# A change to a kernel

A Trainium2 kernel in Tile for eight cores. Each change is traced through the code before it is run; then its result is given, and at the end why.

## The inputs

From the reference program:

~~~python
kernel_name = 'mk_adaln_d1_jaxref_r8_443441'
~~~

The reference program's inputs, by name, type and shape, before any split over the cores:

~~~text
L0_attn_hidden_states: bfloat16 [8, 512, 128]
L0_attn_Wq: bfloat16 [128, 1024]
L0_attn_Wk: bfloat16 [128, 1024]
L0_attn_Wv: bfloat16 [128, 1024]
L0_attn_Wo: bfloat16 [1024, 128]
L0_attn_rel_bias: bfloat16 [32, 16]
L0_ffn_Wg: bfloat16 [8, 128]
L0_ffn_W1: bfloat16 [8, 352, 128]
L0_ffn_W2: bfloat16 [8, 352, 128]
L0_ffn_W3: bfloat16 [8, 128, 352]
L0_c: bfloat16 [8, 128]
L0_wmod: bfloat16 [128, 768]
~~~

## The kernel

This version passes the check below.

~~~python
import ml_dtypes
import numpy as np
from concourse import mybir
import concourse.bass as bass
F = mybir.dt.float32
FR = mybir.dt.float32r
BF = mybir.dt.bfloat16
U32 = mybir.dt.uint32
A = mybir.AluOpType
AF = mybir.ActivationFunctionType
AX = mybir.AxisListType
S, D, H, DK, E, HID = 512, 128, 16, 64, 8, 352
NB, MAXD = 32, 128
SHIFT = 20.0
NEARW = 474
H0 = (0, 128, 224)
GL = 601
RL = 1023
def input_shard_spec():
    ax = ("core_a", "core_b", "hbm")
    return {"L0_attn_hidden_states": (ax, None, None), "L0_c": (ax, None)}
def _bucket(rp):
    rp = np.asarray(rp)
    nb = NB // 2
    ret = (rp > 0).astype(np.int32) * nb
    a = np.abs(rp)
    me = nb // 2
    f = np.maximum(a, 1).astype(np.float32)
    large = me + (np.log(f / np.float32(me)) / np.float32(np.log(MAXD / me)) * np.float32(nb - me)).astype(np.int32)
    large = np.minimum(large, nb - 1)
    return ret + np.where(a < me, a, large)
def _consts():
    n = np.arange(GL)
    oh = np.zeros((NB, GL), np.float32)
    oh[_bucket(383 - n), n] += 1.0
    oh[15] -= 1.0
    dl = np.zeros((NB, 128), np.float32)
    dl[31] += 1.0
    dl[15] -= 1.0
    rel = np.concatenate([oh, dl], 1)
    sel = np.zeros((E, E, 128), np.float32)
    for e in range(E):
        sel[e, e] = 1.0
    return rel, sel.reshape(E, E * 128), np.eye(128, dtype=np.float32)
EBW = {
    0: {0: (0, 218), 1: (0, 256), 2: (0, 256), 3: None},
    1: {0: None, 1: (0, 90), 2: (0, 218), 3: (0, 256)},
}
def kernel(tc, ins, outs):
    nc = tc.nc
    rel_np, sel_np, eye_np = _consts()
    rel_d = nc.inline_tensor(rel_np.astype(ml_dtypes.bfloat16), name="c_rel")
    eye_d = nc.inline_tensor(eye_np, name="c_eye")
    rel2 = np.zeros((NB, RL), np.float32)
    rel2[_bucket(S - 1 - np.arange(RL)), np.arange(RL)] = 1.0
    rel2_d = nc.inline_tensor(rel2, name="c_rel2")
    bex = nc.dram_tensor("bias_rows", [8, 2, 128, RL - 127], F)
    rscr = nc.dram_tensor("r_scratch", [H, RL], F)
    gscr = nc.dram_tensor("g_scratch", [H, GL], F)
    x_in, c_in = ins["L0_attn_hidden_states"], ins["L0_c"]
    PE, ACT, DVE, POOL = (
        mybir.EngineType.PE,
        mybir.EngineType.Activation,
        mybir.EngineType.DVE,
        mybir.EngineType.Pool,
    )
    with tc.sbuf_pool(name="sb", bufs=1) as sb, tc.sbuf_pool(name="wk", bufs=1) as wk, tc.sbuf_pool(
        name="nz", bufs=2
    ) as nz, tc.sbuf_pool(name="fw", bufs=3) as fw, tc.psum_pool(
        name="ps", bufs=1
    ) as ps, tc.sbuf_pool(name="ebp", bufs=3) as ebp, tc.sbuf_pool(name="pp", bufs=5) as pp:
        SP = mybir.EngineType.SP
        EVERY = {PE, ACT, DVE, POOL, SP}
        pro = tc.manual_schedule(engines=EVERY)
        pro.__enter__()
        c_b = sb.tile([128, 1], BF, name="c_b")
        nc.scalar.dma_start(c_b[:], c_in[0:1, :].rearrange("o d -> d o"))
        x_b = sb.tile([128, 4, 128], BF, name="x_b")
        nc.sync.dma_start(x_b[:].rearrange("p (h c) d -> p h c d", h=2), x_in[0].rearrange("(h p c) d -> p h c d", h=2, c=2))
        wmod_b = sb.tile([128, 768], BF, name="wmod_b")
        nc.scalar.dma_start(wmod_b[:], ins["L0_wmod"][:, :])
        nc.scalar.preload_act_table_set("silu_and_others")
        eye = sb.tile([128, 128], F, name="eye")
        nc.sync.dma_start(eye[:], eye_d[:, :])
        relc = sb.tile([NB, GL + 128], BF, name="relc")
        nc.gpsimd.dma_start(relc[:], rel_d[:, :])
        rb_b = sb.tile([NB, H], BF, name="rb_b")
        nc.gpsimd.dma_start(rb_b[:], ins["L0_attn_rel_bias"][:, :])
        wq = sb.tile([128, 1024], BF, name="wq")
        nc.sync.dma_start(wq[:], ins["L0_attn_Wq"][:, :])
        wkk = sb.tile([128, 1024], BF, name="wkk")
        nc.sync.dma_start(wkk[:], ins["L0_attn_Wk"][:, :])
        wv = sb.tile([128, 1024], FR, name="wv")
        nc.gpsimd.dma_start(wv[:], ins["L0_attn_Wv"][:, :])
        warm = sb.tile([128, S], BF, name="warm")
        nc.vector.memset(warm[:], 0.0)
        shiftc = sb.tile([128, 1], F, name="shiftc")
        nc.vector.memset(shiftc[:], -SHIFT)
        epsc = sb.tile([128, 1], F, name="epsc")
        nc.vector.memset(epsc[:], 1e-5)
        nhalf = sb.tile([128, 2], F, name="nhalf")
        nc.vector.memset(nhalf[:], -0.5)
        addc = sb.tile([128, 4], F, name="addc")
        nc.vector.memset(addc[:, 0:4:2], 0.0)
        nc.vector.memset(addc[:, 1:4:2], 1.0)
        vt = sb.tile([128, 4, 8, 3, 64], FR, name="vt")
        nc.gpsimd.memset(vt[:, :, :, 1, :].bitcast(F), 1.0)
        iot = sb.tile([128, 2, E], F, name="iot")
        for e in range(E):
            nc.gpsimd.memset(iot[:, :, e], float(e))
        modv = sb.tile([128, 4], F, name="modv")
        gB = sb.tile([128, 128], F, name="gB")
        gB0 = sb.tile([128, 128], F, name="gB0")
        clow = sb.tile([128, H], F, name="clow")
        ot = sb.tile([128, 8, S], FR, name="ot")
        x2 = sb.tile([128, 4, 128], F, name="x2")
        def gtile(shape, name, dt=F):
            return ps.tile(shape, dt, name=name, tag="g", bufs=3)
        def htile(h, shape, name):
            return ps.tile(shape, F, name=name, tag="m") if h else gtile(shape, name)
        wps = ps.tile([128, S], F, name="wps", tag="m")
        def warmup(n):
            for _ in range(n):
                nc.tensor.matmul(wps[:], warm[:, 0:128], warm[:], start=True, stop=True)
        def filler(n, t=None):
            t = t or ps.tile([128, S], F, name="fil", tag="m")
            for _ in range(n):
                nc.tensor.matmul(t[:], warm[:, 0:128], warm[:], start=True, stop=True)
        sc = wk.tile([128, 1], F, name="sc")
        nc.scalar.activation(sc[:], c_b[:], AF.Silu)
        nc.scalar.preload_act_table_set("natural_log_exp_and_others")
        scp = wk.tile([128, 2], BF, name="scp")
        nc.vector.tensor_copy(scp[:, 0:1], sc[:])
        st = wk.tile([128, 4, 6], F, name="st")
        mv = wk.tile([128, 4, 2], F, name="mv")
        for c in range(4):
            nc.vector.bn_stats(st[:, c, :], x_b[:, c, :])
        nc.vector.tensor_tensor(scp[:, 1:2], sc[:], scp[:, 0:1], op=A.subtract)
        for c in range(4):
            nc.vector.bn_aggr(mv[:, c, :], st[:, c, :])
        rs = wk.tile([128, 4], F, name="rs")
        nc.scalar.activation(rs[:], mv[:, :, 1], AF.Ln, bias=epsc[:, 0:1])
        rstd = wk.tile([128, 4], F, name="rstd")
        nc.scalar.activation(rstd[:], rs[:], AF.Exp, scale=-0.5)
        rb = wk.tile([NB, H], F, name="rb")
        nc.vector.tensor_copy(rb[:], rb_b[:])
        warmup(9)
        gsb = wk.tile([H, GL], F, name="gsb")
        halves = ((0, 301), (301, GL))
        gps = [gtile([H, 301], "gps") for _ in halves]
        mp = gtile([128, 512], "mp")
        for n, i in enumerate((0, 1, 3, 4)):
            for k in range(2):
                nc.tensor.matmul(
                    mp[:, n : n + 1], wmod_b[:, i * 128 : (i + 1) * 128], scp[:, k : k + 1], start=(k == 0), stop=(k == 1)
                )
        for g, (lo, hi) in zip(gps, halves):
            nc.tensor.matmul(g[:, 0 : hi - lo], rb_b[:], relc[:, lo:hi], start=True, stop=True)
            nc.scalar.activation(gsb[:, lo:hi], g[:, 0 : hi - lo], AF.Exp)
        nc.sync.dma_start(gscr[:, :], gsb[:])
        xh = wk.tile([128, 4, 128], F, name="xh", tag="xh")
        h32 = wk.tile([128, S], F, name="h32", tag="h32")
        hh = sb.tile([128, S], BF, name="hh")
        hl = sb.tile([128, S], BF, name="hl")
        hhr = sb.tile([128, S], BF, name="hhr")
        hlr = sb.tile([128, S], BF, name="hlr")
        hr = sb.tile([128, S], FR, name="hr")
        hTs = []
        for c in range(4):
            nc.vector.tensor_scalar(xh[:, c, :], x_b[:, c, :], mv[:, c, 0:1], rstd[:, c : c + 1], op0=A.subtract, op1=A.mult)
            if c == 1:
                nc.vector.tensor_tensor(modv[:], mp[:, 0:4], addc[:], op=A.add)
            if c % 2 == 0:
                hTs.append(gtile([128, 256], "hT"))
            nc.tensor.transpose(hTs[-1][:, c % 2 * 128 : c % 2 * 128 + 128], xh[:, c, :], eye[:])
        for h in range(2):
            cols = slice(h * 256, h * 256 + 256)
            nc.scalar.activation(
                h32[:, cols].rearrange("d (p c) -> d c p", c=2),
                hTs[h][:].rearrange("d (c p) -> d c p", c=2),
                AF.Identity,
                bias=modv[:, 0:1],
                scale=modv[:, 1:2],
            )
            nc.vector.tensor_copy(hh[:, cols], h32[:, cols])
            nc.vector.tensor_tensor(hl[:, cols], h32[:, cols], hh[:, cols], op=A.subtract)
        warmup(4)
        nc.scalar.copy(hhr[:], hh[:, ::-1])
        nc.vector.tensor_copy(hlr[:], hl[:, ::-1])
        nc.gpsimd.tensor_copy(hr[:], h32[:, ::-1])
        vtc = sb.tile([128, 2, 8, 2, 64], FR, name="vtc")
        def low_table():
            mp2 = htile(1, [128, H], "mp2")
            nc.tensor.matmul(mp2[:], relc[:, GL : GL + 128], rb_b[:], start=True, stop=True)
            nc.scalar.activation(clow[:], mp2[:], AF.Exp)
            for a in range(2):
                nc.gpsimd.tensor_copy(
                    vtc[:, a, :, 1 - a, :],
                    clow[:].rearrange("p (i a) -> p a i", a=2)[:, a, :].unsqueeze(2).to_broadcast([128, 8, 64]),
                )
        gaT = sb.tile([128, 1], F, name="gaT")
        scB = wk.tile([128, 2, 128], BF, name="scB", tag="scB")
        def gate_rows():
            for k in range(2):
                nc.gpsimd.tensor_copy(scB[:, k, :], scp[:, k : k + 1].to_broadcast([128, 128]))
        def gate_vectors():
            mp3 = gtile([128, 129], "mp3")
            for k in range(2):
                nc.tensor.matmul(
                    mp3[:, 0:128], scB[:, k, :], wmod_b[:, 5 * 128 : 6 * 128], start=(k == 0), stop=(k == 1), skip_group_check=True
                )
            for k in range(2):
                nc.tensor.matmul(
                    mp3[:, 128:129], wmod_b[:, 2 * 128 : 3 * 128], scp[:, k : k + 1], start=False, stop=(k == 1), skip_group_check=True
                )
            sg2 = wk.tile([128, 129], F, name="sg2")
            nc.vector.tensor_scalar(sg2[:], mp3[:], 0.0, 2.0, op0=A.is_ge, op1=A.mult)
            gn_ = wk.tile([128, 129], F, name="gn_")
            nc.vector.tensor_scalar(gn_[:], mp3[:], -1.0, 0.25, op0=A.mult, op1=A.max)
            nc.vector.tensor_tensor(gn_[:], gn_[:], mp3[:], op=A.max)
            nc.vector.scalar_tensor_tensor(gB[:], sg2[:, 0:128], -1.0, gn_[:, 0:128], op0=A.add, op1=A.mult)
            nc.vector.scalar_tensor_tensor(gaT[:], sg2[:, 128:129], -1.0, gn_[:, 128:129], op0=A.add, op1=A.mult)
        def load_eb(i):
            t = ebp.tile([128, 2, NEARW], F, name="eb")
            g0 = gscr[2 * i : 2 * i + 2, :]
            nc.sync.dma_start(t[:], bass.AP(tensor=g0.tensor, offset=g0.offset, ap=[[1, 128], [GL, 2], [1, NEARW]]))
            return t
        wo_b = sb.tile([128, 8, 128], BF, name="wo_b")
        wg_b = sb.tile([E, 128], BF, name="wg_b")
        w3t = sb.tile([128, 3, E, 128], BF, name="w3t")
        w1t = sb.tile([128, E * HID], BF, name="w1t")
        w2t = sb.tile([128, E * HID], BF, name="w2t")
        wo_r = sb.tile([128, 8, 128], FR, name="wo_r")
        wgf = wk.tile([E, 128], F, name="wgf")
        sel8 = wk.tile([8, 4, 2, 64], FR, name="sel8", tag="h32")
        zr = wk.tile([8, 2, 64], F, name="zr")
        def late_loads(n):
            if n == 2:
                nc.sync.dma_start(wo_b[:], ins["L0_attn_Wo"].rearrange("(c p) d -> p c d", p=128))
                nc.sync.dma_start(wg_b[:], ins["L0_ffn_Wg"][:, :])
            if n == 4:
                for u, h0 in enumerate(H0):
                    nc.sync.dma_start_transpose(
                        w3t[:, u, :, :].rearrange("p e d -> p (e d)"),
                        ins["L0_ffn_W3"].rearrange("e d h -> (e d) h")[:, h0 : h0 + 128],
                    )
            if n == 6:
                nc.sync.dma_start_transpose(w1t[:, 0 : E * HID], ins["L0_ffn_W1"].rearrange("e h d -> (e h) d"))
            if n == 8:
                nc.sync.dma_start_transpose(w2t[:, 0 : E * HID], ins["L0_ffn_W2"].rearrange("e h d -> (e h) d"))
        def late_prep(n):
            if n == 2:
                gate_rows()
            if n == 3:
                nc.gpsimd.tensor_copy(wgf[:], wg_b[:])
                nc.gpsimd.memset(onec[:], 1.0)
            if n == 6:
                nc.gpsimd.tensor_copy(gB0[:], gB[:])
                nc.gpsimd.memset(gB0[0 : H0[1] + 128 - H0[2], :], 0.0)
            if n == 12:
                for a in range(2):
                    nc.gpsimd.tensor_copy(
                        sel8[:, :, a, :], eye[0:8, a * 4 : a * 4 + 4].unsqueeze(2).to_broadcast([8, 4, 64])
                    )
            if n == 8:
                nc.gpsimd.tensor_copy(wo_r[:, 0:4, :], wo_b[:, 0:4, :])
            if n == 9:
                nc.gpsimd.tensor_copy(wo_r[:, 4:8, :], wo_b[:, 4:8, :])
        qk_hi = sb.tile([128, 8, 2, S], BF, name="qk_hi")
        qk_lo = sb.tile([128, 8, 2, S], BF, name="qk_lo")
        NQ = S // 2
        def proj_qk(i):
            for m, (w, hs_) in enumerate(((wq, (hh, hl)), (wkk, (hhr, hlr)))):
                pj = gtile([128, S], "prj") if i else psa.tile([128, S], F, name="prj0", tag="sp", bufs=2)
                for n in range(2):
                    nc.tensor.matmul(pj[:], w[:, i * 128 : (i + 1) * 128], hs_[n][:], start=(n == 0), stop=(n == 1))
                nc.scalar.copy(qk_hi[:, i, m, :], pj[:])
                nc.vector.tensor_tensor(qk_lo[:, i, m, :], pj[:], qk_hi[:, i, m, :], op=A.subtract)
        def proj_v(j, half):
            pj = htile(j == 3 and half == 0, [128, S], "prv")
            rev = slice((3 - j) * 128, (4 - j) * 128)
            nc.tensor.matmul(pj[:], hr[:, rev], wv[:, half * 512 : (half + 1) * 512], start=True, stop=True)
            srcv = pj[:].rearrange("p (h u d) -> p h u d", u=2, d=64)
            dst = vt[:, j, half * 4 : half * 4 + 4, 0:3:2, :]
            if j % 2:
                nc.vector.tensor_copy(dst, srcv)
            else:
                nc.scalar.copy(dst, srcv)
            if j == 3:
                hs_ = slice(half * 4, half * 4 + 4)
                for a in range(2):
                    nc.gpsimd.tensor_tensor(
                        vtc[:, a, hs_, a, :],
                        vt[:, 3, hs_, 2 * a, :].bitcast(F),
                        clow[:].rearrange("p (i a) -> p a i", a=2)[:, a, hs_].unsqueeze(2).to_broadcast([128, 4, 64]),
                        op=A.mult,
                    )
        Ps, pvt, ozt = {}, {}, {}
        later = []
        JU = {0: ((0, 1), (2, 3)), 1: ((1, 2), (3, 0))}
        def scores(s, u):
            h, i = s
            q0 = h * NQ
            sp = psa.tile([128, 2, 2, NQ], F, name="sp", tag="sp", bufs=2)
            P = pp.tile([128, 2, 2, NQ], FR, name="P")
            for g, j in enumerate(JU[h][u]):
                for n, (kk, qq) in enumerate(((qk_hi, qk_hi), (qk_lo, qk_hi), (qk_hi, qk_lo))):
                    for a in range(2):
                        r = slice(a * 64, a * 64 + 64)
                        nc.tensor.matmul(
                            sp[:, a, g, :],
                            kk[r, i, 1, (3 - j) * 128 : (4 - j) * 128],
                            qq[r, i, 0, q0 : q0 + NQ],
                            start=(n == 0 and g == 0),
                            stop=(n == 2),
                            skip_group_check=True,
                        )
            nc.scalar.activation(P[:], sp[:], AF.Exp, bias=shiftc[:, 0:1], scale=0.25)
            for g, j in enumerate(JU[h][u]):
                if EBW[h][j]:
                    w = EBW[h][j][1]
                    m0 = q0 - 128 * j + 256
                    args = (P[:, :, g, 0:w], P[:, :, g, 0:w].bitcast(F), ebs[s][:, :, m0 : m0 + w])
                    if (h, j) in ((0, 1), (1, 3)) or (s, j) == ((1, 7), 2):
                        later.append((u, args))
                    else:
                        nc.gpsimd.tensor_tensor(*args, op=A.mult)
            Ps[s, u] = P
        def late_mults(us=(0, 1)):
            for u, args in later:
                if u in us:
                    nc.vector.tensor_tensor(*args, op=A.mult)
            later[:] = [x for x in later if x[0] not in us]
        def pv(s):
            h, i = s
            t = gtile([128, 2, NQ], "pv") if s == SL[15] else ps.tile([128, 2, NQ], F, name="pv", tag="m")
            for u in range(2):
                P = Ps.pop((s, u))
                for g, j in enumerate(JU[h][u]):
                    for a in range(2):
                        nc.tensor.matmul(
                            t[:, a, :],
                            (vtc[:, a, i, :, :] if (h, j) == (0, 3) else vt[:, j, i, a : a + 2, :]).rearrange("p u d -> p (u d)"),
                            P[:, a, g, :],
                            start=(u == 0 and g == 0 and a == 0),
                            stop=(u == 1 and g == 1),
                            skip_group_check=True,
                        )
            pvt[s] = t
        def slot_no(s):
            return s[0] * 8 + s[1]
        def evac(s):
            t = pvt.pop(s)
            k = slot_no(s)
            if k % 2 == 0:
                ozt[k // 2] = nz.tile([128, 2, 2, NQ], F, name="oz", bufs=2)
            oz = ozt[k // 2]
            if k == 15:
                nc.scalar.copy(oz[:, k % 2], t[:])
            else:
                nc.vector.tensor_copy(oz[:, k % 2], t[:])
            for dst in ("zr", "zc") if k >= 14 else ("zc",):
                for a in range(2):
                    z = 64 - a * 64
                    row = oz[z : z + 1, k % 2, a, :].rearrange("o (x y) -> o x y", x=4)
                    if dst == "zr":
                        nc.sync.dma_start(zr[a * 4 : a * 4 + 4, k - 14, :], row)
                    else:
                        nc.sync.dma_start(zc[k * 8 + a * 4 : k * 8 + a * 4 + 4, :], row)
        zris = []
        def recip(k):
            if not zris:
                zris.append(wk.tile([8, 2, 64], FR, name="zri", tag="scB"))
            zri = zris[0]
            with nc.allow_low_precision(reason="fp32r matmul operand"):
                nc.vector.reciprocal(zri[:, k - 14, :], zr[:, k - 14, :])
        def spread(k):
            rz = ps.tile([128, 4, NQ // 4], F, name="rz", tag="m")
            for x in range(4):
                nc.tensor.matmul(
                    rz[:, x, :],
                    sel8[:, x, :, :].rearrange("p a d -> p (a d)"),
                    zris[0][:, k - 14, :],
                    start=(x == 0),
                    stop=True,
                    skip_group_check=True,
                )
            inv = rz[:].rearrange("p x y -> p (x y)")
            if k == 15:
                norm_scale(k, inv)
            else:
                rs14 = nz.tile([128, 2, NQ], F, name="lnz", bufs=2)
                nc.scalar.copy(rs14[:, 0, :], inv)
                norm_scale(k, rs14[:, 0, :], nc.gpsimd)
        def norm_scale(k, rz, eng=None):
            h, i = SL[k]
            oz = ozt[k // 2]
            for a in range(2):
                r = slice(a * 64, a * 64 + 64)
                (eng or nc.vector).tensor_tensor(
                    ot[r, i, h * NQ : (h + 1) * NQ].rearrange("k (c p) -> k p c", c=2),
                    oz[r, k % 2, a, :].rearrange("k (p c) -> k p c", c=2),
                    rz[r, :].rearrange("k (p c) -> k p c", c=2),
                    op=A.mult,
                )
        lnzs = {}
        def norm_ln(k):
            oz = ozt[k // 2]
            lnz = nz.tile([128, 2, NQ], F, name="lnz", bufs=2)
            for a in range(2):
                o, z = a * 64, 64 - a * 64
                nc.scalar.activation(lnz[o : o + 64, :, :], oz[z : z + 64, :, a, :], AF.Ln)
            lnzs[k] = lnz
        def norm_exp(k):
            nc.scalar.activation(lnzs[k][:], lnzs[k][:], AF.Exp, scale=-1.0)
        def norm_pair_scale(k):
            for j in range(2):
                norm_scale(k + j, lnzs[k][:, j, :])
        zc = sb.tile([128, NQ // 4], F, name="zc")
        okz = sb.tile([128, 1], F, name="okz")
        okb = sb.tile([H, 1], F, name="okb")
        onec = sb.tile([128, 1], F, name="onec")
        flag = sb.tile([1, 1], mybir.dt.int32, name="flag")
        def in_range(ok, src, lo, hi, shape, name, tag):
            g1 = wk.tile(shape, F, name=name, tag=tag)
            nc.vector.tensor_scalar(g1[:], src[:], lo, None, op0=A.is_ge)
            nc.vector.scalar_tensor_tensor(g1[:], src[:], hi, g1[:], op0=A.is_le, op1=A.mult)
            nc.vector.tensor_reduce(ok[:], g1[:], axis=AX.X, op=A.min)
        def bias_check():
            in_range(okb, gsb, float(np.exp(-30.0)), float(np.exp(30.0)), [H, GL], "gbs", "xh")
        def z_check():
            in_range(okz, zc, 2.0**-60, 2.0**60, [128, NQ // 4], "gzs", "gzs")
        def z_count():
            t = htile(1, [1, 1], "cnt")
            nc.tensor.matmul(t[:], okz[:], onec[:], start=True, stop=False)
            nc.tensor.matmul(t[:], okb[:], onec[0:H, :], start=False, stop=True)
            nc.vector.tensor_scalar(flag[:], t[:], 128.0 + H - 0.5, None, op0=A.is_lt)
        aos = {}
        def wo_part(h, lo, hi):
            if lo == 0:
                aos[h] = gtile([128, NQ], "ao")
            ao = aos[h]
            for i in range(lo, hi):
                nc.tensor.matmul(ao[:], wo_r[:, i, :], ot[:, i, h * NQ : (h + 1) * NQ], start=(i == 0), stop=(i == 7))
        def wo_done(h):
            ao = aos[h]
            aoT = nz.tile([128, NQ], F, name="tmp", tag="tmp")
            if h:
                nc.scalar.activation(aoT[:], ao[:], AF.Identity, scale=gaT[:, 0:1])
            else:
                nc.vector.tensor_scalar(aoT[:], ao[:], gaT[:, 0:1], None, op0=A.mult)
            aos[h] = aoT
        def wo_mm(h):
            wo_part(h, 0, 8)
            wo_done(h)
        h2f = sb.tile([128, S], F, name="h2f")
        h2b = sb.tile([128, S], BF, name="h2b")
        wgT = wk.tile([128, E], F, name="wgT")
        def wg_prep():
            t = gtile([128, E], "wgp")
            nc.tensor.transpose(t[:], wgf[:], eye[0:E, 0:E])
            nc.vector.tensor_copy(wgT[:], t[:])
        xh2s, lns = {}, {}
        wts = sb.tile([128, 4, E], F, name="wts")
        def ln2_a(h):
            aoT = aos.pop(h)
            cs = slice(2 * h, 2 * h + 2)
            at = htile(h, [128, 2, 128], "at")
            for c in range(2):
                nc.tensor.transpose(at[:, c, :], aoT[:, c * 128 : (c + 1) * 128], eye[:])
            nc.vector.tensor_tensor(x2[:, cs, :], at[:], x_b[:, cs, :], op=A.add)
            st = nz.tile([128, 2, 6], F, name="st2")
            for c in range(2):
                nc.vector.bn_stats(st[:, c, :], x2[:, 2 * h + c, :])
            lns[h] = st
        def ln2_s(h):
            st = lns[h]
            mv = nz.tile([128, 2, 2], F, name="mv2")
            for c in range(2):
                nc.vector.bn_aggr(mv[:, c, :], st[:, c, :])
            rs = nz.tile([128, 2], F, name="rs2")
            nc.vector.tensor_scalar(rs[:], mv[:, :, 1], 1e-5, None, op0=A.add)
            rstd = nz.tile([128, 2], F, name="rstd2")
            lns[h] = (mv, rs, rstd)
        def ln2_r(h, act=False):
            mv, rs, rstd = lns[h]
            if act:
                nc.scalar.activation(rs[:], rs[:], AF.Ln)
                nc.scalar.activation(rstd[:], rs[:], AF.Exp, scale=-0.5)
            else:
                nc.gpsimd.tensor_tensor(rstd[:], rs[:], nhalf[:], op=A.pow)
        def ln2_x(h):
            mv, rs, rstd = lns.pop(h)
            xh2 = nz.tile([128, 2, 128], F, name="xh2", bufs=1)
            for c in range(2):
                nc.vector.tensor_scalar(
                    xh2[:, c, :], x2[:, 2 * h + c, :], mv[:, c, 0:1], rstd[:, c : c + 1], op0=A.subtract, op1=A.mult
                )
            xh2s[h] = xh2
        def ln2_b(h):
            xh2 = xh2s.pop(h)
            t = htile(h, [128, NQ], "hT2")
            for c in range(2):
                nc.tensor.transpose(t[:, c * 128 : (c + 1) * 128], xh2[:, c, :], eye[:])
            hs_ = slice(h * NQ, (h + 1) * NQ)
            if h:
                nc.scalar.activation(h2f[:, hs_], t[:], AF.Identity, bias=modv[:, 2:3], scale=modv[:, 3:4])
            else:
                nc.vector.tensor_scalar(h2f[:, hs_], t[:], modv[:, 3:4], modv[:, 2:3], op0=A.mult, op1=A.add)
            (nc.gpsimd if h else nc.vector).tensor_copy(h2b[:, hs_], h2f[:, hs_])
        rts, rbs = {}, {}
        def router_a(h):
            t = gtile([128, 2, E], "scp2")
            for c in range(2):
                nc.tensor.matmul(
                    t[:, c, :], h2f[:, h * NQ + c * 128 : h * NQ + (c + 1) * 128], wgT[:], start=True, stop=True
                )
            rts[h] = t
        def router_b(h):
            t = rts.pop(h)
            scs = nz.tile([128, 2, E], F, name="scs")
            nc.vector.tensor_copy(scs[:], t[:])
            m8 = nz.tile([128, 2, 8], F, name="m8")
            i8 = nz.tile([128, 2, 8], U32, name="i8")
            for c in range(2):
                nc.vector.max(m8[:, c, :], scs[:, c, :])
            for c in range(2):
                nc.vector.max_index(i8[:, c, :], m8[:, c, :], scs[:, c, :])
            rbs[h] = (scs, i8)
        def router_c(h):
            scs, i8 = rbs.pop(h)
            idf = nz.tile([128, 2, 2], F, name="idf")
            nc.gpsimd.tensor_copy(idf[:], i8[:, :, 0:2])
            mk0 = nz.tile([128, 2, E], F, name="mk0")
            mk1 = nz.tile([128, 2, E], F, name="mk1")
            nc.vector.tensor_tensor(mk0[:], iot[:], idf[:, :, 0:1].to_broadcast([128, 2, E]), op=A.is_equal)
            nc.vector.tensor_tensor(mk1[:], iot[:], idf[:, :, 1:2].to_broadcast([128, 2, E]), op=A.is_equal)
            mk = nz.tile([128, 2, E], F, name="mk")
            nc.gpsimd.tensor_tensor(mk[:], mk0[:], mk1[:], op=A.add)
            nc.gpsimd.tensor_tensor(wts[:, 2 * h : 2 * h + 2, :], mk[:], scs[:], op=A.mult)
        chunks = [(e, u, h0) for e in range(E) for u, h0 in enumerate(H0)]
        sgs, acts, ys = {}, {}, {}
        def gate(h, k):
            fine = (h, k) == (1, 11)
            gt = pf.tile([128, 2, NQ], F, name="gt", tag="gt", bufs=2)
            for n in range(2):
                e, u, h0 = chunks[2 * k + n]
                col = e * HID + h0
                nc.tensor.matmul(
                    gt[:, n, :], w1t[:, col : col + 128], h2b[:, h * NQ : (h + 1) * NQ], start=True, stop=True, skip_group_check=True
                )
            sg = fw.tile([128, 2, NQ], BF, name="sg")
            for n in range(2) if fine else ():
                nc.scalar.activation(sg[:, n, :], gt[:, n, :], AF.Silu)
            if not fine:
                nc.scalar.activation(sg[:], gt[:], AF.Silu)
            sgs[h, k] = sg
        def upm(h, k):
            ut = pf.tile([128, 2, NQ], F, name="ut", tag="ut", bufs=2)
            for n in range(2):
                e, u, h0 = chunks[2 * k + n]
                col = e * HID + h0
                nc.tensor.matmul(
                    ut[:, n, :], w2t[:, col : col + 128], h2b[:, h * NQ : (h + 1) * NQ], start=True, stop=True, skip_group_check=True
                )
            act = fw.tile([128, 2, NQ], BF, name="act")
            sg = sgs.pop((h, k))
            if (h, k) == (1, 11):
                for n in range(2):
                    nc.vector.tensor_tensor(act[:, n, :], ut[:, n, :], sg[:, n, :], op=A.mult)
            else:
                nc.vector.tensor_tensor(act[:], ut[:], sg[:], op=A.mult)
            acts[h, k] = act
        def ymm(h, k):
            act = acts.pop((h, k))
            for n in range(2):
                e, u, h0 = chunks[2 * k + n]
                if u == 0:
                    ys[h] = gtile([128, 2, 128], "y")
                y = ys[h]
                for c in range(2):
                    nc.tensor.matmul(
                        y[:, c, :],
                        act[:, n, c * 128 : (c + 1) * 128],
                        w3t[:, u, e, :],
                        start=(u == 0 and c == 0),
                        stop=(u == 2),
                        skip_group_check=True,
                    )
                if u == 2:
                    combine(h, e, y)
        def combine(h, e, y):
            wt = wts[:, 2 * h : 2 * h + 2, :]
            xs = x2[:, 2 * h : 2 * h + 2, :]
            if e >= E - 2 or (h == 1 and e == 3):
                for c in range(2):
                    nc.vector.scalar_tensor_tensor(
                        mine[:, h, c, :] if e == E - 1 else xs[:, c, :],
                        y[:, c, :],
                        wt[:, c, e : e + 1],
                        xs[:, c, :],
                        op0=A.mult,
                        op1=A.add,
                    )
            else:
                yw = fw.tile([128, 2, 128], F, name="yw")
                for c in range(2):
                    nc.scalar.activation(yw[:, c, :], y[:, c, :], AF.Identity, scale=wt[:, c, e : e + 1])
                nc.gpsimd.tensor_tensor(xs, xs, yw[:], op=A.add)
        def w3_group(u):
            w = w3t[:, u, :, :]
            g = gB0 if u == 2 else gB
            nc.vector.tensor_tensor(w, w, g[:].unsqueeze(1).to_broadcast([128, E, 128]), op=A.mult)
        def slow_attention():
            rt = pp.tile([128, 2, 2, NQ], FR, name="P")
            oh2 = rt[0:NB, :, :, :].rearrange("p a b c -> p (a b c)").bitcast(F)[:, 0:RL]
            nc.sync.dma_start(oh2, rel2_d[:, :])
            gt2 = pp.tile([128, 2, 2, NQ], FR, name="P")
            tb = gt2[0:H, :, :, :].rearrange("p a b c -> p (a b c)").bitcast(F)[:, 0:RL]
            for lo, hi in ((0, 512), (512, RL)):
                t = gtile([H, 512], "rtab")
                nc.tensor.matmul(t[:, 0 : hi - lo], rb[:], oh2[:, lo:hi], start=True, stop=True)
                nc.vector.tensor_copy(tb[:, lo:hi], t[:, 0 : hi - lo])
            nc.sync.dma_start(rscr[:, :], tb)
            r0 = rscr[0:1, :]
            nc.sync.dma_start(
                bex.rearrange("i a p n -> p (i a) n"),
                bass.AP(tensor=r0.tensor, offset=r0.offset, ap=[[1, 128], [RL, H], [1, RL - 127]]),
            )
            with tc.For_i(0, 8, 1) as i:
                vs_t = pp.tile([128, 4, 1, 3, 64], FR, name="P")
                nc.vector.tensor_copy(vs_t[:], vt[:, :, bass.ds(i, 1), :, :].bitcast(F))
                qs_t = pp.tile([128, 2, 1, 2, S], BF, name="P")
                nc.vector.tensor_copy(qs_t[:, 0], qk_hi[:, bass.ds(i, 1), :, :])
                nc.vector.tensor_copy(qs_t[:, 1], qk_lo[:, bass.ds(i, 1), :, :])
                for a in range(2):
                    for c in range(4):
                        slow_block(i, a, c, vs_t, qs_t)
        def slow_block(i, a, c, vs_t, qs_t):
            r = slice(a * 64, a * 64 + 64)
            bt = pp.tile([128, 2, 2, NQ], FR, name="P")
            bias = bt[:, 0, :, :].rearrange("p a b -> p (a b)").bitcast(F)
            sc_t = bt[:, 1, :, :].rearrange("p a b -> p (a b)").bitcast(F)
            pt_t = pp.tile([128, 2, 2, NQ], FR, name="P")
            pT = pt_t[:, 0, :, :].rearrange("p a b -> p (a b)")
            d = bass.ds(i, 1)
            nc.sync.dma_start(bias, bex[d, a, :, 128 * c : 128 * c + S].rearrange("o p n -> (o p) n"))
            t = gtile([128, S], "ssc")
            for n, (kk, qq) in enumerate(((0, 0), (1, 0), (0, 1))):
                nc.tensor.matmul(
                    t[:],
                    qs_t[r, qq, 0, 0, c * 128 : (c + 1) * 128],
                    qs_t[r, kk, 0, 1, :],
                    start=(n == 0),
                    stop=(n == 2),
                )
            nc.vector.scalar_tensor_tensor(sc_t, t[:], 0.25, bias, op0=A.mult, op1=A.add)
            mx = nz.tile([128, 4], F, name="smx")
            nc.vector.tensor_reduce(mx[:, 0:1], sc_t, axis=AX.X, op=A.max)
            nc.vector.tensor_scalar(mx[:, 1:2], mx[:, 0:1], -1.0, None, op0=A.mult)
            nc.scalar.activation(bias, sc_t, AF.Exp, bias=mx[:, 1:2])
            nc.vector.tensor_reduce(mx[:, 2:3], bias, axis=AX.X, op=A.add)
            nc.vector.reciprocal(mx[:, 3:4], mx[:, 2:3])
            nc.vector.tensor_scalar(bias, bias, mx[:, 3:4], None, op0=A.mult)
            tt = gtile([128, 4, 128], "spt")
            for n in range(4):
                nc.tensor.transpose(tt[:, n, :], bias[:, n * 128 : (n + 1) * 128], eye[:])
            nc.vector.tensor_copy(pT, tt[:].rearrange("p a b -> p (a b)"))
            o = gtile([128, 128], "spo")
            for n in range(4):
                nc.tensor.matmul(
                    o[:],
                    vs_t[:, 3 - n, 0, a : a + 2, :].rearrange("p u d -> p (u d)"),
                    pT[:, n * 128 : (n + 1) * 128],
                    start=(n == 0),
                    stop=(n == 3),
                )
            h, lo = c // 2, (c % 2) * 64
            nc.vector.tensor_copy(
                ot[r, d, h * NQ : (h + 1) * NQ].rearrange("k o (c p) -> k (o p) c", c=2)[:, lo : lo + 64, :],
                o[r, :].rearrange("k (p c) -> k p c", c=2),
            )
        mine = sb.tile([128, 2, 2, 128], BF, name="mine")
        def ffn_step(h, k):
            if k + 2 < 12:
                gate(h, k + 2)
                upm(h, k + 2)
            elif (h, k) == (0, 10):
                gate(1, 0)
                upm(1, 0)
            ymm(h, k)
        def slow_ffn():
            with tc.For_i(0, E, 1) as e:
                y = gtile([128, 2, 128], "sy")
                for u, h0 in enumerate(H0):
                    t = pf.tile([128, 2, NQ], F, name="sgt", tag="gt", bufs=2)
                    for n, w in enumerate((w1t, w2t)):
                        nc.tensor.matmul(
                            t[:, n, :],
                            w[:, bass.ds(e * HID + h0, 128)],
                            h2b[:, 0:NQ],
                            start=True,
                            stop=True,
                            skip_group_check=True,
                        )
                    sg = pp.tile([128, 2, NQ], BF, name="P")
                    nc.scalar.activation(sg[:, 0, :], t[:, 0, :], AF.Silu)
                    act = pp.tile([128, 2, NQ], BF, name="P")
                    nc.vector.tensor_tensor(act[:, 0, :], t[:, 1, :], sg[:, 0, :], op=A.mult)
                    for c in range(2):
                        nc.tensor.matmul(
                            y[:, c, :],
                            act[:, 0, c * 128 : (c + 1) * 128],
                            w3t[:, u, bass.ds(e, 1), :].rearrange("p o n -> p (o n)"),
                            start=(u == 0 and c == 0),
                            stop=(u == 2),
                            skip_group_check=True,
                        )
                for c in range(2):
                    nc.vector.scalar_tensor_tensor(
                        x2[:, c, :], y[:, c, :], wts[:, c, bass.ds(e, 1)], x2[:, c, :], op0=A.mult, op1=A.add
                    )
            nc.vector.tensor_copy(mine[:, 0, :, :], x2[:, 0:2, :])
            for k in range(1):
                sg = pp.tile([128, 2, NQ], BF, name="P")
                for n, w in enumerate((w1t, w2t)):
                    t = pf.tile([128, 2, NQ], F, name="sgt", tag="gt", bufs=2)
                    for j in range(2):
                        e, u, h0 = chunks[2 * k + j]
                        nc.tensor.matmul(
                            t[:, j, :], w[:, e * HID + h0 : e * HID + h0 + 128], h2b[:, NQ:], start=True, stop=True, skip_group_check=True
                        )
                    if n == 0:
                        nc.scalar.activation(sg[:], t[:], AF.Silu)
                    else:
                        nc.vector.tensor_tensor(acts[1, k][:], t[:], sg[:], op=A.mult)
        every = [sb.tile([128, 8, 256], BF, name=f"every{h}") for h in range(2)]
        def exchange(h, parts):
            w = 128 // parts
            rows = [slice(i * w, (i + 1) * w) for i in range(parts)]
            with tc.collective(
                replica_groups=[list(range(8))], shared_outs=[every[h][r] for r in rows], sems=parts
            ) as cc:
                for r, recv in zip(rows, cc.sems):
                    cc.remote_dma_broadcast_einops(
                        every[h][r],
                        mine[r, h, :, :].rearrange("p c d -> p (c d)"),
                        remote_sem=recv,
                        repeat="R p f -> S p R f",
                    )
                for n, (r, recv) in enumerate(zip(rows, cc.sems)):
                    cc.wait_inc(recv, 16, acquire=[every[h][r]])
                    (nc.scalar if n % 2 else nc.sync).dma_start(
                        outs[0][:, h * NQ + 2 * r.start : h * NQ + 2 * r.stop, :].rearrange(
                            "r (p c) d -> p r (c d)", c=2
                        ),
                        every[h][r],
                    )
        pro.__exit__(None, None, None)
        SL = [(h, i) for h in range(2) for i in range(8)]
        psa_cm = tc.psum_pool(name="psa", bufs=1)
        psa = psa_cm.__enter__()
        ebs = {}
        dums = wk.tile([128, 1], F, name="dums")
        with tc.manual_schedule(engines={PE, ACT, POOL, SP}):
            ebs[0, 0] = load_eb(0)
            ebs[0, 1] = load_eb(1)
            proj_qk(0)
            low_table()
            for j in range(4):
                proj_v(j, 0)
            proj_qk(1)
            dve = tc.manual_schedule(engines={DVE})
            dve.__enter__()
            for n in range(16):
                s = SL[n]
                if n + 2 < 16:
                    ebs[SL[n + 2]] = load_eb(SL[n + 2][1])
                late_loads(n)
                if n == 15:
                    norm_ln(12)
                    norm_exp(12)
                scores(s, 0)
                scores(s, 1)
                if n == 15:
                    nc.scalar.activation(dums[:], shiftc[:], AF.Silu)
                if n < 6:
                    proj_qk(n + 2)
                if 1 <= n < 5:
                    proj_v(n - 1, 1)
                if n >= 1:
                    pv(SL[n - 1])
                    if n == 15:
                        router_a(0)
                        filler(6, gtile([128, S], "fil"))
                    evac(SL[n - 1])
                    if n == 15:
                        late_mults((0,))
                        router_b(0)
                        late_mults()
                        router_c(0)
                late_prep(n)
                late_mults()
                if n == 14:
                    ln2_b(0)
                if 3 <= n < 14 and n % 2:
                    norm_ln(n - 3)
                if 4 <= n < 15 and n % 2 == 0:
                    norm_exp(n - 4)
                    norm_pair_scale(n - 4)
                if n == 2:
                    bias_check()
                if n == 5:
                    gate_vectors()
                if n in (7, 10, 11):
                    w3_group((7, 10, 11).index(n))
                if n == 9:
                    wg_prep()
                if n == 11:
                    wo_mm(0)
                if n == 12:
                    ln2_a(0)
                    ln2_s(0)
                if n == 13:
                    ln2_r(0, True)
                    ln2_x(0)
            psa_cm.__exit__(None, None, None)
            pf_cm = tc.psum_pool(name="pf", bufs=1)
            pf = pf_cm.__enter__()
            for m in range(2):
                gate(0, m)
            pv(SL[15])
            for m in range(2):
                upm(0, m)
            recip(14)
            evac(SL[15])
            for j in range(2):
                norm_scale(12 + j, lnzs[12][:, j, :], nc.gpsimd)
            for k in range(12):
                if k == 2:
                    recip(15)
                ffn_step(0, k)
                if k == 0:
                    wo_part(1, 0, 4)
                if k == 1:
                    spread(14)
                if k == 2:
                    wo_part(1, 4, 6)
                    spread(15)
                if k == 4:
                    wo_part(1, 6, 8)
                    wo_done(1)
                if k == 5:
                    ln2_a(1)
                    ln2_s(1)
                    ln2_r(1)
                if k == 6:
                    filler(1)
                    ln2_x(1)
                if k == 7:
                    filler(1)
                    ln2_b(1)
                if k == 8:
                    z_check()
                if k == 10:
                    z_count()
            filler(4, gtile([128, S], "fil"))
            unsafe = nc.values_load(flag[0:1, 0:1], min_val=0, max_val=1)
            dve.__exit__(None, None, None)
            with tc.If(unsafe > 0):
                slow_attention()
                for h in range(2):
                    wo_mm(h)
                    ln2_a(h)
                    ln2_s(h)
                    ln2_r(h)
                    ln2_x(h)
                    ln2_b(h)
                router_a(0)
                router_b(0)
                router_c(0)
                nc.scalar.preload_act_table_set("silu_and_others")
                slow_ffn()
            exchange(0, 1)
            with tc.manual_schedule(engines={DVE}):
                gate(1, 1)
                router_a(1)
                router_b(1)
                upm(1, 1)
                router_c(1)
                for k in range(12):
                    ffn_step(1, k)
            exchange(1, 4)
        pf_cm.__exit__(None, None, None)
~~~

## The check

Each version is built for the chip and then run in the instruction-level simulator with its race detector on. The run must end, and the outputs must be finite and agree with the reference within bounds. A version can fail by a data race, a semaphore race, a deadlock, NaN or inf, wrong values, a read of memory that it has not written, or a refusal by the build. The simulator fills memory that was never written with NaN and refuses most reads of bytes that still belong to an earlier tile. Tile gives a tile its slot at its first write; tiles of one tag take their slots in the order in which the code first writes them, while other ready work may be reordered; a deadlock over slots is found when the kernel is built. The race detector takes semaphore waits and drains, with what follows from them, as order. Queue order serves between TensorE's matmuls and transposes, except in the row-tile case below; on another engine it does not order a compute instruction's write after an earlier compute instruction's read, whatever the distance. It also counts as data races, when nothing orders them, two engines on one PSUM bank and 32-partition quadrant, reads included; two matmuls from different row tiles of one tiling mode into one bank and quadrant; and two Pool instructions in which different Q7 cores both read or both write the same 16 partitions, the cores being counted from each operand's start partition. A wait on an engine's compute instruction covers its earlier compute instructions. Most reads of SBUF or PSUM bytes last written under another tensor's name are refused, padding included.

## Change 1, to the kernel above

~~~diff
--- before.py
+++ after.py
@@ -91,7 +91,6 @@
         wkk = sb.tile([128, 1024], BF, name="wkk")
         nc.sync.dma_start(wkk[:], ins["L0_attn_Wk"][:, :])
         wv = sb.tile([128, 1024], FR, name="wv")
-        nc.gpsimd.dma_start(wv[:], ins["L0_attn_Wv"][:, :])
         warm = sb.tile([128, S], BF, name="warm")
         nc.vector.memset(warm[:], 0.0)
         shiftc = sb.tile([128, 1], F, name="shiftc")
@@ -104,10 +103,7 @@
         nc.vector.memset(addc[:, 0:4:2], 0.0)
         nc.vector.memset(addc[:, 1:4:2], 1.0)
         vt = sb.tile([128, 4, 8, 3, 64], FR, name="vt")
-        nc.gpsimd.memset(vt[:, :, :, 1, :].bitcast(F), 1.0)
         iot = sb.tile([128, 2, E], F, name="iot")
-        for e in range(E):
-            nc.gpsimd.memset(iot[:, :, e], float(e))
         modv = sb.tile([128, 4], F, name="modv")
         gB = sb.tile([128, 128], F, name="gB")
         gB0 = sb.tile([128, 128], F, name="gB0")
@@ -133,60 +129,78 @@
         nc.vector.tensor_copy(scp[:, 0:1], sc[:])
         st = wk.tile([128, 4, 6], F, name="st")
         mv = wk.tile([128, 4, 2], F, name="mv")
-        for c in range(4):
-            nc.vector.bn_stats(st[:, c, :], x_b[:, c, :])
-        nc.vector.tensor_tensor(scp[:, 1:2], sc[:], scp[:, 0:1], op=A.subtract)
-        for c in range(4):
-            nc.vector.bn_aggr(mv[:, c, :], st[:, c, :])
-        rs = wk.tile([128, 4], F, name="rs")
-        nc.scalar.activation(rs[:], mv[:, :, 1], AF.Ln, bias=epsc[:, 0:1])
         rstd = wk.tile([128, 4], F, name="rstd")
-        nc.scalar.activation(rstd[:], rs[:], AF.Exp, scale=-0.5)
+        xh = wk.tile([128, 4, 128], F, name="xh", tag="xh")
+        def norm1(h, lo=False):
+            for c in (2 * h, 2 * h + 1):
+                nc.vector.bn_stats(st[:, c, :], x_b[:, c, :])
+            if lo:
+                nc.vector.tensor_tensor(scp[:, 1:2], sc[:], scp[:, 0:1], op=A.subtract)
+            for c in (2 * h, 2 * h + 1):
+                nc.vector.bn_aggr(mv[:, c, :], st[:, c, :])
+            cs = slice(2 * h, 2 * h + 2)
+            nc.gpsimd.tensor_scalar(rstd[:, cs], mv[:, cs, 1], 1e-5, None, op0=A.add)
+            nc.gpsimd.tensor_tensor(rstd[:, cs], rstd[:, cs], nhalf[:], op=A.pow)
+        def apply1(h):
+            for c in (2 * h, 2 * h + 1):
+                nc.vector.tensor_scalar(
+                    xh[:, c, :], x_b[:, c, :], mv[:, c, 0:1], rstd[:, c : c + 1], op0=A.subtract, op1=A.mult
+                )
         rb = wk.tile([NB, H], F, name="rb")
-        nc.vector.tensor_copy(rb[:], rb_b[:])
         warmup(9)
         gsb = wk.tile([H, GL], F, name="gsb")
         halves = ((0, 301), (301, GL))
-        gps = [gtile([H, 301], "gps") for _ in halves]
         mp = gtile([128, 512], "mp")
-        for n, i in enumerate((0, 1, 3, 4)):
-            for k in range(2):
-                nc.tensor.matmul(
-                    mp[:, n : n + 1], wmod_b[:, i * 128 : (i + 1) * 128], scp[:, k : k + 1], start=(k == 0), stop=(k == 1)
-                )
-        for g, (lo, hi) in zip(gps, halves):
-            nc.tensor.matmul(g[:, 0 : hi - lo], rb_b[:], relc[:, lo:hi], start=True, stop=True)
-            nc.scalar.activation(gsb[:, lo:hi], g[:, 0 : hi - lo], AF.Exp)
-        nc.sync.dma_start(gscr[:, :], gsb[:])
-        xh = wk.tile([128, 4, 128], F, name="xh", tag="xh")
         h32 = wk.tile([128, S], F, name="h32", tag="h32")
         hh = sb.tile([128, S], BF, name="hh")
         hl = sb.tile([128, S], BF, name="hl")
         hhr = sb.tile([128, S], BF, name="hhr")
         hlr = sb.tile([128, S], BF, name="hlr")
         hr = sb.tile([128, S], FR, name="hr")
-        hTs = []
-        for c in range(4):
-            nc.vector.tensor_scalar(xh[:, c, :], x_b[:, c, :], mv[:, c, 0:1], rstd[:, c : c + 1], op0=A.subtract, op1=A.mult)
-            if c == 1:
-                nc.vector.tensor_tensor(modv[:], mp[:, 0:4], addc[:], op=A.add)
-            if c % 2 == 0:
-                hTs.append(gtile([128, 256], "hT"))
-            nc.tensor.transpose(hTs[-1][:, c % 2 * 128 : c % 2 * 128 + 128], xh[:, c, :], eye[:])
+        norm1(0, True)
+        apply1(0)
+        for n, i in enumerate((0, 1, 3, 4)):
+            for k in range(2):
+                nc.tensor.matmul(
+                    mp[:, n : n + 1], wmod_b[:, i * 128 : (i + 1) * 128], scp[:, k : k + 1], start=(k == 0), stop=(k == 1)
+                )
+        norm1(1)
+        nc.vector.tensor_tensor(modv[:], mp[:, 0:4], addc[:], op=A.add)
+        apply1(1)
         for h in range(2):
+            hT = gtile([128, 256], "hT")
+            for c in range(2):
+                nc.tensor.transpose(hT[:, c * 128 : c * 128 + 128], xh[:, 2 * h + c, :], eye[:])
+            if h == 0:
+                lo, hi = halves[0]
+                g = gtile([H, 301], "gps")
+            else:
+                lo, hi = halves[1]
+                g = wps[0:H, 0:301]
+            nc.tensor.matmul(g[:, 0 : hi - lo], rb_b[:], relc[:, lo:hi], start=True, stop=True)
+            nc.scalar.activation(gsb[:, lo:hi], g[:, 0 : hi - lo], AF.Exp)
             cols = slice(h * 256, h * 256 + 256)
             nc.scalar.activation(
                 h32[:, cols].rearrange("d (p c) -> d c p", c=2),
-                hTs[h][:].rearrange("d (c p) -> d c p", c=2),
+                hT[:].rearrange("d (c p) -> d c p", c=2),
                 AF.Identity,
                 bias=modv[:, 0:1],
                 scale=modv[:, 1:2],
             )
+        nc.sync.dma_start(gscr[:, :], gsb[:])
+        nc.gpsimd.memset(vt[:, :, :, 1, :].bitcast(F), 1.0)
+        for e in range(E):
+            nc.gpsimd.memset(iot[:, :, e], float(e))
+        for n in range(2):
+            nc.gpsimd.dma_start(wv[:, n * 512 : n * 512 + 512], ins["L0_attn_Wv"][:, n * 512 : n * 512 + 512])
+        for h in range(2):
+            cols = slice(h * 256, h * 256 + 256)
             nc.vector.tensor_copy(hh[:, cols], h32[:, cols])
             nc.vector.tensor_tensor(hl[:, cols], h32[:, cols], hh[:, cols], op=A.subtract)
         warmup(4)
         nc.scalar.copy(hhr[:], hh[:, ::-1])
         nc.vector.tensor_copy(hlr[:], hl[:, ::-1])
+        nc.vector.tensor_copy(rb[:], rb_b[:])
         nc.gpsimd.tensor_copy(hr[:], h32[:, ::-1])
         vtc = sb.tile([128, 2, 8, 2, 64], FR, name="vtc")
         def low_table():
~~~

### Trace

1. The diff in order.
 - The `wv` load leaves its early place on the Pool queue.
 - The `vt` ones memset and the eight `iot` memsets leave their early places.
 - The ACT Ln/Exp for `rstd`, tile `rs` and the two loops over `c` go. `norm1(h)` and `apply1(h)` come in, with Pool `tensor_scalar` and `pow` on `rstd[:, cs]`.
 - `rb` is copied later. The two `gps` tiles (tag "g", 3 slots) become one "g" tile plus a view of `wps` (tag "m", 1 slot).
 - The `mp` matmuls move after `apply1(0)`, and `modv` moves between `norm1(1)` and `apply1(1)`.
 - `hTs` becomes `hT`, one per trip. The `gscr` store, memsets and a `wv` load in two column halves follow.

2. `wv`: trips n=0,1 write columns 0:512 and 512:1024 of a [128,1024] tile from the same columns of `L0_attn_Wv`. Every byte is written under `wv`. The float32r destination makes these casting DMAs. The Trainium skill's DMA page ties a cast to the GpSimd path, and `nc.gpsimd.dma_start` is that path. The first reader is `proj_v(0, 0)`, in the next section and reading `wv[:, 0:512]`; it is traced after both loads.

3. `vt` and `iot`: is anything read before its memset? `vt[:, :, :, 1, :]` is read by `pv`, the outer planes are written by `proj_v`, and `iot` is read by `router_c`. All come after the prologue, so the moved memsets are still traced first and the tracked dependence remains.

4. `norm1(0, True)`: DVE writes `st` for c=0,1, then `scp[:, 1:2]`, then `mv` for c=0,1. Pool reads `mv[:, 0:2, 1]`, shape [128,2], and writes `rstd[:, 0:2]`, [128,2]. `nhalf` is [128,2], set by `nc.vector.memset(nhalf[:], -0.5)` above. `pow` gives (var+1e-5)^-0.5, equal to exp(-0.5·ln(var+eps)), so the value is the same. All operands are SBUF fp32, so the ban on Pool touching PSUM is not met. `epsc` is now written and never read, which leaves no read open.

5. Is the Pool pair a race? The second instruction reads what the first wrote, and writes it in place. Both start at partition 0, so core k serves partitions 16k to 16k+15 in each; no core reads another's partitions. The read-after-write is within one tile, and Tile tracks it and emits the wait. The in-place form gives each element its own address. For h=1 the columns are 2:4, disjoint from the columns 0 and 1 that `apply1(0)` reads on DVE.

6. Queue orders for a cycle, since the prologue holds all five engines to code order.
 - DVE: stats 0,1; `scp` low; aggr 0,1; `apply1(0)`; stats and aggr 2,3; `modv`; `apply1(1)`; then `hh`, `hl`, `hlr`, `rb`.
 - Pool: two DMAs; rstd pair 0; rstd pair 1; memsets; `wv`; `hr`.
 - PE: nine warm-ups; eight `mp` matmuls; two transposes; gps 0; two transposes; gps 1; four warm-ups.
 - ACT: Silu; Exp half 0; Identity 0; Exp half 1; Identity 1; `hhr`.
 `apply1(0)` waits on Pool pair 0, which waits on DVE aggr 0,1 ahead of it. `modv` waits on PE `mp`, which waits only on warm-ups, `wmod_b` and `scp`. Transposes 0 wait on `apply1(0)`; Identity 0 waits on transposes 0 and `modv`. Each arrow points to earlier work.

7. Tag "g", 3 slots, in order of first write: `mp`, `hT` 0, `gps`, `hT` 1. The fourth needs a free slot. The last reader of `mp` is `modv`, traced before the h loop and dependent on nothing after `mp`. So `hT` 1 gets its slot without a cycle. Later "g" tiles follow the release of `hT` and `gps`, whose readers are ACT instructions already listed.

8. The `wps` view: `g = wps[0:H, 0:301]` is [16,301] in a one-bank tile of 512 fp32. Trip h=1 has lo, hi = 301, 601, width 300, so the matmul writes and the Exp reads `g[:, 0:300]`, exactly equal. Slicing a view again is what `tb[:, lo:hi]` does in `slow_attention`. The bytes read were last written under `wps`, by that matmul with start=True, which overwrites the warm-up zeros.

9. Bank conflict on `wps`: `warmup(9)` writes before, `warmup(4)` after the Exp read. The later warm-ups write [128,512], overlapping the read, so Tile makes PE wait for ACT. Is the K=32 matmul a row-tile clash with the K=128 warm-ups? The warm-ups span all rows and are a different tiling mode, so the check's case of two row tiles of one mode does not arise; queue order serves there. Next on tag "m" is `mp2` in `low_table`, first written after the last `wps` write.

10. `gps` on trip h=0: width 301, columns 0:301 of `gsb`; trip h=1 fills 301:601. Together they fill 601 columns before `gscr` is stored. `load_eb` reads `gscr` after that store in trace order. `bias_check` reads `gsb` fully written.

11. `mp`: is `scp[:, 1:2]` ready? `norm1(0, True)` writes it before the matmuls in code. The four column groups run one after another in the bank; each start clears bits but not data, and each pair closes before the next start. `modv` reads only columns 0:4, all written.

12. `hT` trips: transposes use `xh[:, 2*h + c]`, so h=0 takes 0,1 and h=1 takes 2,3, written by `apply1(0)` and `apply1(1)`. `h32` columns are 0:256 and 256:512, both done before the second h loop makes `hh` and `hl` and before `hhr`, `hlr` and `hr` read in reverse.

13. Names: `rs`, `gps` and `hTs` have no later use; `ln2_s` and `ln2_a` make their own `rs` and `st`. `rb` is read only in `slow_attention`, after its moved copy. ACT after the preload runs Exp, Identity and Copy; exp is in the named set, and the skill puts identity and copy in every set. Tag "xh" passes to `gbs` after the transposes.

14. Weighing: no slot cycle, unwritten read or unordered access was found. The riskiest new access is the Exp read of the `wps` view between two warm-up batches, closed by the tracked overlap on one tile. Second is the Pool pow in place, closed by equal start partitions and the tracked dependence. A pass is forecast.

Verdict before the run: it passes the check (chance of passing: 89 in 100).

### Result

The version passed the check.

## Why change 1 passed

A near version deadlocked:

~~~text
concourse.bass_interp.DeadlockException: Deadlock detected!
Tile gps_227 (needed by I-228, InstMatmult from kernel.py::187) is waiting for a slot of tag 'm' of pool 'ps' (bufs=1); all of that tag's slots are held by wps_165.
If the tiles on a line above must be live at the same time, raise bufs= for their tag or give some of them another tag.
Core 0, ins I-229, InstActivation from kernel.py::188 deadlocked waiting for instruction I-228, InstMatmult from kernel.py::187 to complete in instruction I-229
Core 0, ins I-230, InstActivation from kernel.py::190 deadlocked waiting for instruction I-229, InstActivation from kernel.py::188 to start in instruction I-230
[cut]
~~~

From that version to this one (the hunks that bear on the fault; 3 others are left out):

~~~diff
--- before.py
+++ after.py
@@ -171,9 +165,8 @@
                     mp[:, n : n + 1], wmod_b[:, i * 128 : (i + 1) * 128], scp[:, k : k + 1], start=(k == 0), stop=(k == 1)
                 )
+        norm1(1)
+        nc.vector.tensor_tensor(modv[:], mp[:, 0:4], addc[:], op=A.add)
+        apply1(1)
         for h in range(2):
-            if h:
-                norm1(1)
-                nc.vector.tensor_tensor(modv[:], mp[:, 0:4], addc[:], op=A.add)
-                apply1(1)
             hT = gtile([128, 256], "hT")
             for c in range(2):
@@ -184,5 +177,5 @@
             else:
                 lo, hi = halves[1]
-                g = ps.tile([H, 301], F, name="gps", tag="m")
+                g = wps[0:H, 0:301]
             nc.tensor.matmul(g[:, 0 : hi - lo], rb_b[:], relc[:, lo:hi], start=True, stop=True)
             nc.scalar.activation(gsb[:, lo:hi], g[:, 0 : hi - lo], AF.Exp)
~~~

The easiest place to break is the second half of the bias table. Tag "m" of pool `ps` has `bufs=1`, and `wps` holds that slot from `warmup(9)` until its last use in `warmup(4)`, which stands after the h loop. The prologue's `manual_schedule` keeps code order on PE, so `warmup(4)` cannot run before the matmul of trip h=1.

The near version had `g = ps.tile([H, 301], F, name="gps", tag="m")`. That needs a new slot at its first write, I-228, while `wps` still owes the later warm-ups. The message says this: `gps_227` waits for tag 'm', "all of that tag's slots are held by wps_165". I-229 and I-230 wait behind it. The rule comes from the check's slot rule and the message.

`g = wps[0:H, 0:301]` asks for no slot. The start=True matmul writes `g[:, 0:300]`, exactly what the Exp reads, and `warmup(4)` must wait for that read, as both are on one tile.

The other protected place is `modv`. The near version wrote it under `if h`, while trip 0's Identity already reads it as bias and scale; its failure there is likely, but not run. Here `modv` stands before the loop, with `mp` released in time for the fourth "g" tile.

On a chip. No chip run of this version is shown, and a pass in the simulator leaves that open.

The trace in hindsight. The forecast was right. Steps 7 to 9 decided it: "g" slots suffice, `wps` is reused as a view, and `mp2` comes after its last write. Step 6 closed the order of `modv` before Identity 0. The trace never says that a separate "m" tile here would deadlock, though its facts imply it.

Step 13, "ACT after the preload runs Exp, Identity and Copy", holds only for the prologue: later `norm_ln` runs Ln and `dums` runs Silu.

Step 9's "a different tiling mode" for the K=32 matmul rests on inference; the pass shows only that the checker reports no clash in this run. The pass also settles, in the simulator, the in-place Pool pow and the split `wv` load.

To carry over. When a one-slot tag is reused within a manual schedule that lists the engine of the new tile's first write, check whether the holding tile is used again later in that schedule on the same engine: a new tile of that tag then deadlocks, while a view of the holder does not.
